# Starting offsets on thirteen cross-engine semaphores, with every wait on them shifted to match

A Trainium2 kernel in raw Bass, reviewed for correctness before it was run.

## The reference

~~~python
import numpy as np
import jax
import jax.numpy as jnp
def _softmax(x, axis=-1):
    return jax.nn.softmax(x, axis=axis)
def _gelu(x):
    return jax.nn.gelu(x, approximate=True)
def _silu(x):
    return jax.nn.silu(x)
def _sigmoid(x):
    return jax.nn.sigmoid(x)
def _layernorm(x, axis=-1, eps=1e-5):
    m = jnp.mean(x, axis=axis, keepdims=True)
    v = jnp.var(x, axis=axis, keepdims=True)
    return (x - m) / jnp.sqrt(v + eps)
def _scatter_add(tgt, idx, src, axis=0):
    return tgt.at[idx].add(src)
def _segment_sum(src, seg, n):
    return jax.ops.segment_sum(src, seg, n)
kernel_name = 'mk_conv_preact_d2_conv_nhwc96_ab3936'
def setup_inputs(seed: int = 0):
    np.random.seed(seed)
    _w = jnp.asarray
    def _rec_inputs():
        import jax
        import jax.numpy as jnp
        _gk = jax.random.key(seed)
        x = -0.0001538 + 1 * jax.random.normal(jax.random.fold_in(_gk, 1), (16, 64, 64, 96), jnp.float32)
        return x
    x = _rec_inputs()
    def _L0_conv_setup():
        import jax, jax.numpy as jnp
        import numpy as np
        UP = 2
        def _rect_1d(N, cutoff, edge_val):
            lo = int(N * cutoff // 2)
            hi = int(N - lo)
            r = np.ones(N, dtype=np.float32)
            r[lo + 1:hi] = 0.0
            if cutoff * N % 2 == 0:
                r[lo] = edge_val
                r[hi] = edge_val
            return r
        def _rect_mask_rfft(N, cutoff, edge_val):
            r = _rect_1d(N, cutoff, edge_val)
            m = r[:, None] * r[None, :]
            return jnp.asarray(m[:, :N // 2 + 1])
        def _upsample_rfft(x):
            B, C, H, W = x.shape
            z = jnp.zeros((B, C, H, UP, W, UP), x.dtype)
            z = z.at[:, :, :, 0, :, 0].set(x)
            xu = z.reshape(B, C, H * UP, W * UP)
            mask = _rect_mask_rfft(W * UP, 1.0 / UP, 1.0)
            xf = jnp.fft.rfft2(xu) * (UP * UP) * mask
            return jnp.fft.irfft2(xf, s=(H * UP, W * UP)).astype(x.dtype)
        def _lpf_rfft(x, cutoff=0.5):
            H, W = (x.shape[-2], x.shape[-1])
            mask = _rect_mask_rfft(W, cutoff, 0.5)
            xf = jnp.fft.rfft2(x) * mask
            return jnp.fft.irfft2(xf, s=(H, W)).astype(x.dtype)
        key = jax.random.key(seed)
        ks = jax.random.split(key, 6)
        B, H, W, dim = (16, 64, 64, 96)
        hidden = 4 * dim
        x = jax.random.normal(ks[0], (B, H, W, dim), jnp.float32)
        W1 = jax.random.normal(ks[1], (hidden, dim), jnp.float32) * 0.02
        b1 = jnp.zeros((hidden,), jnp.float32)
        W2 = jax.random.normal(ks[2], (dim, hidden), jnp.float32) * 0.02
        b2 = jnp.zeros((dim,), jnp.float32)
        init_coef = jnp.asarray([0.0169394634313126, 0.5, 0.3078363963999393], jnp.float32)
        coef = jnp.tile(init_coef[None, :], (hidden, 1))
        return {'x': x, 'W1': W1, 'b1': b1, 'W2': W2, 'b2': b2, 'coef': coef}
    _L0_conv_all = _L0_conv_setup()
    _L0_conv_in = {k: v for k, v in _L0_conv_all.items() if k in ('W1', 'b1', 'W2', 'b2', 'coef', )}
    del _L0_conv_all
    def _L1_conv_setup():
        import jax, jax.numpy as jnp
        import numpy as np
        def _mamba(u, W_in, conv_w, conv_b, W_x, W_dt, b_dt, A_log, D, W_out):
            Bsz, L, _ = u.shape
            d_inner, d_conv = conv_w.shape
            dt_rank = W_dt.shape[1]
            d_state = A_log.shape[1]
            xz = jnp.einsum('blc,ec->ble', u, W_in)
            xs, z = jnp.split(xz, 2, axis=-1)
            xp = jnp.pad(xs, ((0, 0), (d_conv - 1, 0), (0, 0)))
            xc = sum((xp[:, k:k + L, :] * conv_w[:, k] for k in range(d_conv))) + conv_b
            xc = jax.nn.silu(xc)
            dbc = jnp.einsum('bld,ed->ble', xc, W_x)
            dt = dbc[..., :dt_rank]
            Bm = dbc[..., dt_rank:dt_rank + d_state]
            Cm = dbc[..., dt_rank + d_state:]
            delta = jax.nn.softplus(jnp.einsum('blr,dr->bld', dt, W_dt) + b_dt)
            A = -jnp.exp(A_log)
            dA = jnp.exp(delta[..., None] * A)
            dBu = delta[..., None] * Bm[:, :, None, :] * xc[..., None]
            def step(h, inp):
                dA_t, dBu_t, C_t = inp
                h = dA_t * h + dBu_t
                y = jnp.einsum('bdn,bn->bd', h, C_t)
                return (h, y)
            h0 = jnp.zeros((Bsz, d_inner, d_state), u.dtype)
            _, ys = jax.lax.scan(step, h0, (jnp.swapaxes(dA, 0, 1), jnp.swapaxes(dBu, 0, 1), jnp.swapaxes(Cm, 0, 1)))
            y = jnp.swapaxes(ys, 0, 1) + xc * D
            y = y * jax.nn.silu(z)
            return jnp.einsum('bld,cd->blc', y, W_out)
        key = jax.random.key(seed)
        ks = jax.random.split(key, 8)
        B, H, W, d_model = (2, 96, 96, 96)
        d_state, d_conv, expand = (16, 3, 2)
        d_inner = expand * d_model
        dt_rank = -(-d_model // 16)
        x = jax.random.normal(ks[0], (B, H, W, d_model), jnp.float32)
        W_in = jax.random.normal(ks[1], (2 * d_inner, d_model), jnp.float32) * d_model ** (-0.5)
        conv_w = jax.random.normal(ks[2], (d_inner, d_conv), jnp.float32) * d_conv ** (-0.5)
        conv_b = jnp.zeros((d_inner,), jnp.float32)
        W_x = jax.random.normal(ks[3], (dt_rank + 2 * d_state, d_inner), jnp.float32) * d_inner ** (-0.5)
        W_dt = jax.random.normal(ks[4], (d_inner, dt_rank), jnp.float32) * dt_rank ** (-0.5)
        b_dt = jnp.log(jnp.expm1(jnp.full((d_inner,), 0.01, jnp.float32)))
        A_log = jnp.log(jnp.broadcast_to(jnp.arange(1, d_state + 1, dtype=jnp.float32), (d_inner, d_state)))
        D = jnp.ones((d_inner,), jnp.float32)
        W_out = jax.random.normal(ks[5], (d_model, d_inner), jnp.float32) * d_inner ** (-0.5)
        return {'x': x, 'W_in': W_in, 'conv_w': conv_w, 'conv_b': conv_b, 'W_x': W_x, 'W_dt': W_dt, 'b_dt': b_dt, 'A_log': A_log, 'D': D, 'W_out': W_out}
    _L1_conv_all = _L1_conv_setup()
    _L1_conv_in = {k: v for k, v in _L1_conv_all.items() if k in ('W_in', 'conv_w', 'conv_b', 'W_x', 'W_dt', 'b_dt', 'A_log', 'D', 'W_out', )}
    del _L1_conv_all
    return {
        "x": x,
        "L0_conv_W1": _L0_conv_in["W1"],
        "L0_conv_b1": _L0_conv_in["b1"],
        "L0_conv_W2": _L0_conv_in["W2"],
        "L0_conv_b2": _L0_conv_in["b2"],
        "L0_conv_coef": _L0_conv_in["coef"],
        "L1_conv_W_in": _L1_conv_in["W_in"],
        "L1_conv_conv_w": _L1_conv_in["conv_w"],
        "L1_conv_conv_b": _L1_conv_in["conv_b"],
        "L1_conv_W_x": _L1_conv_in["W_x"],
        "L1_conv_W_dt": _L1_conv_in["W_dt"],
        "L1_conv_b_dt": _L1_conv_in["b_dt"],
        "L1_conv_A_log": _L1_conv_in["A_log"],
        "L1_conv_D": _L1_conv_in["D"],
        "L1_conv_W_out": _L1_conv_in["W_out"],
    }
def reference(x, L0_conv_W1, L0_conv_b1, L0_conv_W2, L0_conv_b2, L0_conv_coef, L1_conv_W_in, L1_conv_conv_w, L1_conv_conv_b, L1_conv_W_x, L1_conv_W_dt, L1_conv_b_dt, L1_conv_A_log, L1_conv_D, L1_conv_W_out):
    import jax
    import jax.numpy as jnp
    def _L0_conv_ref(x, W1, b1, W2, b2, coef):
        import jax, jax.numpy as jnp
        import numpy as np
        UP = 2
        def _rect_1d(N, cutoff, edge_val):
            lo = int(N * cutoff // 2)
            hi = int(N - lo)
            r = np.ones(N, dtype=np.float32)
            r[lo + 1:hi] = 0.0
            if cutoff * N % 2 == 0:
                r[lo] = edge_val
                r[hi] = edge_val
            return r
        def _rect_mask_rfft(N, cutoff, edge_val):
            r = _rect_1d(N, cutoff, edge_val)
            m = r[:, None] * r[None, :]
            return jnp.asarray(m[:, :N // 2 + 1])
        def _upsample_rfft(x):
            B, C, H, W = x.shape
            z = jnp.zeros((B, C, H, UP, W, UP), x.dtype)
            z = z.at[:, :, :, 0, :, 0].set(x)
            xu = z.reshape(B, C, H * UP, W * UP)
            mask = _rect_mask_rfft(W * UP, 1.0 / UP, 1.0)
            xf = jnp.fft.rfft2(xu) * (UP * UP) * mask
            return jnp.fft.irfft2(xf, s=(H * UP, W * UP)).astype(x.dtype)
        def _lpf_rfft(x, cutoff=0.5):
            H, W = (x.shape[-2], x.shape[-1])
            mask = _rect_mask_rfft(W, cutoff, 0.5)
            xf = jnp.fft.rfft2(x) * mask
            return jnp.fft.irfft2(xf, s=(H, W)).astype(x.dtype)
        xc = jnp.transpose(x, (0, 3, 1, 2))
        xu = _upsample_rfft(xc)
        h = jnp.transpose(xu, (0, 2, 3, 1))
        h = h @ W1.T + b1
        h = coef[:, 0] + coef[:, 1] * h + coef[:, 2] * (h * h)
        h = h @ W2.T + b2
        hc = jnp.transpose(h, (0, 3, 1, 2))
        hl = _lpf_rfft(hc, cutoff=0.5)
        out = hl[:, :, ::2, ::2]
        return jnp.transpose(out, (0, 2, 3, 1))
    def _L1_conv_ref(x, W_in, conv_w, conv_b, W_x, W_dt, b_dt, A_log, D, W_out):
        import jax, jax.numpy as jnp
        import numpy as np
        def _mamba(u, W_in, conv_w, conv_b, W_x, W_dt, b_dt, A_log, D, W_out):
            Bsz, L, _ = u.shape
            d_inner, d_conv = conv_w.shape
            dt_rank = W_dt.shape[1]
            d_state = A_log.shape[1]
            xz = jnp.einsum('blc,ec->ble', u, W_in)
            xs, z = jnp.split(xz, 2, axis=-1)
            xp = jnp.pad(xs, ((0, 0), (d_conv - 1, 0), (0, 0)))
            xc = sum((xp[:, k:k + L, :] * conv_w[:, k] for k in range(d_conv))) + conv_b
            xc = jax.nn.silu(xc)
            dbc = jnp.einsum('bld,ed->ble', xc, W_x)
            dt = dbc[..., :dt_rank]
            Bm = dbc[..., dt_rank:dt_rank + d_state]
            Cm = dbc[..., dt_rank + d_state:]
            delta = jax.nn.softplus(jnp.einsum('blr,dr->bld', dt, W_dt) + b_dt)
            A = -jnp.exp(A_log)
            dA = jnp.exp(delta[..., None] * A)
            dBu = delta[..., None] * Bm[:, :, None, :] * xc[..., None]
            def step(h, inp):
                dA_t, dBu_t, C_t = inp
                h = dA_t * h + dBu_t
                y = jnp.einsum('bdn,bn->bd', h, C_t)
                return (h, y)
            h0 = jnp.zeros((Bsz, d_inner, d_state), u.dtype)
            _, ys = jax.lax.scan(step, h0, (jnp.swapaxes(dA, 0, 1), jnp.swapaxes(dBu, 0, 1), jnp.swapaxes(Cm, 0, 1)))
            y = jnp.swapaxes(ys, 0, 1) + xc * D
            y = y * jax.nn.silu(z)
            return jnp.einsum('bld,cd->blc', y, W_out)
        B, H, W, C = x.shape
        y = _mamba(x.reshape(B, H * W, C), W_in, conv_w, conv_b, W_x, W_dt, b_dt, A_log, D, W_out)
        return y.reshape(B, H, W, C)
    def _gn(v, G=32, eps=1e-5):
        B_, H_, W_, C_ = v.shape
        g = v.reshape(B_, H_, W_, G, C_ // G)
        m = jnp.mean(g, axis=(1, 2, 4), keepdims=True)
        s = jnp.var(g, axis=(1, 2, 4), keepdims=True)
        return ((g - m) / jnp.sqrt(s + eps)).reshape(v.shape)
    def _ln_c(v, eps=1e-6):
        m = jnp.mean(v, axis=-1, keepdims=True)
        s = jnp.var(v, axis=-1, keepdims=True)
        return (v - m) / jnp.sqrt(s + eps)
    def _ln_t(v, eps=1e-5):
        m = jnp.mean(v, axis=-1, keepdims=True)
        s = jnp.var(v, axis=-1, keepdims=True)
        return (v - m) / jnp.sqrt(s + eps)
    def _to_tokens(v):
        B_, H_, W_, C_ = v.shape
        return v.reshape(B_, H_ * W_, C_)
    def _from_tokens(t, like):
        return t.reshape(like.shape)
    x = x + _L0_conv_ref(_gn(x), L0_conv_W1, L0_conv_b1, L0_conv_W2, L0_conv_b2, L0_conv_coef)
    x = x + _L1_conv_ref(_gn(x), L1_conv_W_in, L1_conv_conv_w, L1_conv_conv_b, L1_conv_W_x, L1_conv_W_dt, L1_conv_b_dt, L1_conv_A_log, L1_conv_D, L1_conv_W_out)
    return x
_drawn_inputs = setup_inputs
def setup_inputs(seed=0):
    import zlib
    import numpy as np
    out = dict(_drawn_inputs(seed))
    spreads = {'L0_conv_b1': (0.0, 0.342),
     'L0_conv_b2': (0.0, 0.1),
     'L1_conv_conv_b': (0.0, 0.1),
     'L1_conv_b_dt': (-4.600166320800781, 0.6),
     'L1_conv_D': (1.0, 0.2)}
    factors = {}
    for name, (base, spread) in spreads.items():
        noise = np.random.default_rng([zlib.crc32(name.encode()), seed]).standard_normal(out[name].shape)
        drawn = base * np.exp(spread * noise) if base else spread * noise
        out[name] = jnp.asarray(drawn.astype(out[name].dtype))
    for name, factor in factors.items():
        out[name] = (out[name] * factor).astype(out[name].dtype)
    return out
~~~

## The kernel before

This version passed the check below.

Parts that the change does not touch are left out, as marked.

~~~python
from contextlib import ExitStack
import numpy as np
import concourse.bass as bass
from concourse import mybir
F32 = mybir.dt.float32
BF16 = mybir.dt.bfloat16
ALU = mybir.AluOpType
ACT = mybir.ActivationFunctionType
NS, HH, WW, C = 16, 64, 64, 96
L = HH * WW
GROUP = 3
HID = 384
NF = HID // 128
GW, GH = 100, 98
NB = GW // 4
BC = 4 * GH
DI, DSTATE, RANK = 192, 16, 6
T = 512
NC8 = L // T
NJ, NQ = DI // 32, DSTATE // 4
NU = NJ * NQ
XB_H = 8
LEAD = 2
# ... lines 24 to 55 left out
def build(nc, A):
    ctx = ExitStack()
    with ctx:
        def sb(name, shape, dt=F32):
            return ctx.enter_context(nc.sbuf_tensor(name, shape, dt))
        def ps(name, shape):
            return ctx.enter_context(nc.psum_tensor(name, shape, F32))
        def sem(name):
            return ctx.enter_context(nc.semaphore(name))
        t1_d = nc.dram_tensor("t1_scratch", [NS, GW, HH * C], F32, kind="Internal").ap()
        v2_d = nc.dram_tensor("v2_scratch", [NS, HH, GW, C], F32, kind="Internal").ap()
        x1_d = nc.dram_tensor("x1_scratch", [NS, C, L], F32, kind="Internal").ap()
        dl_d = nc.dram_tensor("delta_scratch", [2, DI, T], F32, kind="Internal").ap()
        du_d = nc.dram_tensor("deltax_scratch", [2, DI, T], F32, kind="Internal").ap()
# ... lines 70 to 169 left out
        dve_xcs = sem("dve_xcs")
        pe_z = sem("pe_z")
        act_tz = sem("act_tz")
        dve_zs = sem("dve_zs")
        pe_dbc = sem("pe_dbc")
        act_dbc = sem("act_dbc")
# ... lines 176 to 184 left out
        pe_b = sem("pe_b")
        pe_c = sem("pe_c")
        act_c = sem("act_c")
        act_a = sem("act_a")
        dve_bu = sem("dve_bu")
        dve_h = sem("dve_h")
        dve_stt = sem("dve_stt")
        pool_hc = sem("pool_hc")
        pe_red = sem("pe_red")
        dve_y = sem("dve_y")
        pe_out = sem("pe_out")
        act_out = sem("act_out")
        out_st = [sem("out_st0"), sem("out_st1")]
        xtok = A["x"].rearrange("s h w c -> s (h w) c")
        otok = A["out"].rearrange("s h w c -> s (h w) c")
        def tok(ap, s, t0_, n):
            v = ap[bass.ds(val(s), 1), t0_:t0_ + n, :].rearrange("o t c -> (o t) c")
            return v.rearrange("(i p) c -> p i c", p=128)
        loads = [
# ... lines 204 to 222 left out
        N_FREE = len(loads) - 3
        PRE = [merged(0, 0, 1), merged(0, 1, 1), merged(1, 1, 1)]
        FULL = merged(1, 1, 1)
        TAIL = [merged(1, 1, 0), merged(1, 0, 0), []]
        SETUP_STEPS = 2
        N_SETUP = 15
# ... lines 229 to 231 left out
        LOOPS = NS - len(TAIL)
        UF = len(FULL)
# ... lines 234 to 236 left out
        class Count:
# ... lines 238 to 248 left out
            __rmul__ = __mul__
        def val(v):
            return v.multiples[v.m] + v.c if isinstance(v, Count) else v
        class Steps:
            def __init__(self, plan, base, s):
                self.plan, self.base, self.s = plan, base, s
                self.at = {st: i for i, (_, st) in enumerate(plan)}
            def done(self, eng, i):
                wait(eng, pe_conv, self.base + i + 1)
            def freed(self, eng, i):
                wait(eng, cb_free[i % 2], self.half(i))
            def freed_all(self, eng, steps):
                for p in range(2):
                    same = [i for i in steps if i % 2 == p]
                    if same:
                        self.freed(eng, max(same))
            def half(self, i):
                if isinstance(self.base, int):
                    return (self.base + i) // 2 + 1
                return self.s * (UF // 2) + (base_full // 2 + i // 2 + 1)
        def run(eng, loop, multiples, unit_fn, step_fn, begin_fn, a_fn, c_fn):
            for it, plan in enumerate(PRE):
                st = Steps(plan, starts[it], it - len(PRE))
                begin_fn(st)
                for i in range(len(plan)):
                    step_fn(st, i)
            for k in range(LEAD):
                for n in range(NU):
                    a_fn(0, k, n)
            def iteration(s, plan, base, last):
                st = Steps(plan, base, s)
                begin_fn(st)
                i = 0
                for k in range(NC8):
                    for n in range(NU):
                        unit_fn(s, k, n)
                        ka = k + LEAD
                        if ka < NC8:
                            a_fn(s, ka, n)
                        elif not last:
                            a_fn(s + 1, ka - NC8, n)
                        while i < len(plan) and plan[i][0] <= k * NU + n:
                            step_fn(st, i)
                            i += 1
                    c_fn(s, k)
            with loop(0, LOOPS) as sample:
                s = Count({m: eng.snap(sample * m) if m > 1 else sample for m in multiples})
                iteration(s, FULL, s * UF + base_full, False)
            base = base_tail
            for t, plan in enumerate(TAIL):
                iteration(LOOPS + t, plan, base, t == len(TAIL) - 1)
                base += len(plan)
        def wait(eng, sm, v):
            if not isinstance(v, int) or v > 0:
                eng.wait_ge(sm, val(v))
                if eng is nc.sync and isinstance(v, Count):
                    eng.sem_inc(sp_passed, 1)
        def lagged(G, k, n):
            return G * NU + (max(n, 0) if k == 0 else n)
        def stage_sample(st, name):
            return st.s + {"S": 3, "W": 2, "D": 1}[name[0]]
        MULT = {
            "sp": [1, 8, 24, 64, 96, UF // 2, 128, 192, UF, 208, 256],
            "pe": [2, 4, 5, 8, 16, 24, 32, 64, 80, 96, UF // 2, 128, 192, UF],
            "act": [1, 5, 8, 16, 24, 32, 64, UF // 2, 128, 192, UF, 208, 256],
            "dve": [1, 2, 4, 5, 8, 16, 24, 32, 96, 97, UF // 2, 128, 192, UF, 256],
            "pool": [1, 16, 24, 32, UF // 2, 192, UF],
        }
        block = ctx.enter_context(nc.Block())
        @block.sync
        def _(sp):
            for dst, src in loads[:N_FREE]:
                sp.dma_start(dst, src).then_inc(ld_w, 16)
            wait(sp, zset, 3)
            for dst, src in loads[N_FREE:]:
                sp.dma_start(dst, src).then_inc(ld_w, 16)
            def load_xb(st, b):
                x = stage_sample(st, "S")
                sp.dma_start(xb[:, b % 2], tok(xtok, x, b * T, T)).then_inc(xb_ld[b % 2], 16)
            def load_t1(st, m):
                w = stage_sample(st, "W")
                src = t1_d[bass.ds(val(w), 1)].rearrange("o w f -> (o w f)").rearrange(
                    "(i p c) -> p i c", p=128, c=C)[:, 5 * m:5 * m + 5, :]
                sp.dma_start(t1r[:, m % 2], src).then_inc(t1_ld[m % 2], 16)
            def load_rr(st, m):
                d = stage_sample(st, "D")
                src = v2_d[bass.ds(val(d), 1), 4 * m:4 * m + 4].rearrange("o h w c -> (o h) w c").rearrange(
                    "h w c -> w h c")
                sp.dma_start(rr[:, m % 2], src).then_inc(rr_ld[m % 2], 16)
            def load_xp(st, k):
                d = stage_sample(st, "D")
                sp.dma_start(xp[:, k % 2], tok(xtok, d, k * T, T)).then_inc(xp_ld[k % 2], 16)
            def begin(st):
                if not st.plan:
                    return
                wait(sp, pe_conv, st.base)
                if ("ST", 0) in st.at:
                    load_xb(st, 0)
                    load_xb(st, 1)
                if ("WG", 0) in st.at:
                    w = stage_sample(st, "W")
                    for p in range(2):
                        wait(sp, t1_st[p], (w + 1) * 64)
                    load_t1(st, 0)
                    load_t1(st, 1)
                if ("DG", 0) in st.at:
# ... lines 355 to 360 left out
            def step(st, i):
                name, b = st.plan[i][1][:2]
                if name == "SB":
                    x = stage_sample(st, "S")
                    st.freed_all(sp, [i, st.at[("SA", b)]])
                    dst = t1_d[bass.ds(val(x), 1), :, b * XB_H * C:(b + 1) * XB_H * C].rearrange(
                        "o w f -> (o w) f")
                    sp.dma_start(dst, t1s[:, b % 2].rearrange("p h c -> p (h c)"))\
# ... lines 369 to 377 left out
                if name == "W_dn":
                    w = stage_sample(st, "W")
                    st.freed(sp, i)
                    dst = v2_d[bass.ds(val(w), 1), :, 4 * b:4 * b + 4, :].rearrange("o h w c -> (o h) (w c)")
                    sp.dma_start(dst, v2s[:, b % 2]).then_inc(v2_st[b % 2], 16)
                if name == "D_xt" and b + 2 < NC8:
# ... lines 384 to 390 left out
                if name == "D_hi":
                    d = stage_sample(st, "D")
                    st.freed_all(sp, [i, st.at[("D_lo", b)]])
                    dst = x1_d[bass.ds(val(d), 1), :, b * T:(b + 1) * T].rearrange("o c t -> (o c) t")
                    sp.dma_start(dst, x1s[:, b % 2]).then_inc(x1_st[b % 2], 16)
            def a_part(s, k, n):
                G = s * NC8 + k
                if n == 0:
                    for p in range(2):
                        wait(sp, x1_st[p], (s + 1) * 64)
                    wait(sp, pe_out, G - 2)
                    src = x1_d[bass.ds(val(s), 1), :, k * T:(k + 1) * T].rearrange("o c t -> (o c) t")
                    sp.dma_start(x1c[:, k % 4], src).then_inc(x1c_ld[k % 4], 16)
                if n == 21:
# ... lines 405 to 407 left out
                    sp.dma_start(dl_d[k % 2].rearrange("(t p) f -> p t f", p=C), t0[:, :, :])\
                        .then_inc(dl_st, 16)
                    wait(sp, dve_sp, G * 3 + 3)
                    sp.dma_start(du_d[k % 2].rearrange("(t p) f -> p t f", p=C), t1[:, :, :])\
                        .then_inc(du_st, 16)
            def spread(s, k):
                G = s * NC8 + k
                wait(sp, dl_st, (G + 1) * 16)
                wait(sp, act_a, (G - 1) * NU)
                for r in range(4):
                    sp.dma_start(rep_d[32 * r:32 * r + 32, k % 2],
                                 dl_d[k % 2].rearrange("(j p) f -> p j f", p=32))\
                        .then_inc(rd_ld[k % 2], 16)
                wait(sp, du_st, (G + 1) * 16)
                wait(sp, dve_bu, (G - 1) * (NU // 2))
                for r in range(4):
                    sp.dma_start(rep_u[32 * r:32 * r + 32, k % 2],
                                 du_d[k % 2].rearrange("(j p) f -> p j f", p=32))\
                        .then_inc(ru_ld[k % 2], 16)
            def a_with_spread(s, k, n):
                a_part(s, k, n)
                if n == 23:
                    spread(s, k)
            def c_part(s, k):
                G = s * NC8 + k
                wait(sp, act_out, G + 1)
                sp.dma_start(tok(otok, s, k * T, T), os_[:, k % 2]).then_inc(out_st[k % 2], 16)
            run(nc.sync, nc.sync.Fori, MULT["sp"], lambda s, k, n: None, step, begin, a_with_spread, c_part)
            for p in range(2):
                wait(sp, out_st[p], NS * NC8 // 2 * 16)
                wait(sp, rd_ld[p], NS * NC8 // 2 * 64)
                wait(sp, ru_ld[p], NS * NC8 // 2 * 64)
        @block.tensor
        def _(pe):
            wait(pe, ld_w, 16 * len(loads))
            wait(pe, setup_v, 5)
            for f in range(NF):
                mm = pe.matmul(cb[0:C, 0, 0:C], g2[:, 0, f, 0:C], g2[:, 1, f, 0:C], start=(f == 0), stop=(f == NF - 1))
            mm.then_inc(pe_conv, 1)
            for f in range(NF):
                mm = pe.matmul(cb[0:C, 1, 0:1], w2t[:, f, :], fcst[:, f:f + 1], start=(f == 0), stop=(f == NF - 1))
            mm.then_inc(pe_conv, 1)
            wait(pe, setup_v, N_SETUP)
            wait(pe, setup_a, 3)
            def step(st, i):
                name, b = st.plan[i][1][:2]
                bank = cb[:, i % 2]
                x = stage_sample(st, name)
                at = st.at
                made = {"W_f": [("W_up", b), ("WG", 0)], "W_2": [("W_f", b, f) for f in range(NF)],
                        "W_dn": [("W_2", b)], "D_lo": [("D_xt", b)], "D_hi": [("D_xt", b)]}.get(name, [])
                st.freed_all(pe, [i - 2] + [at[m] for m in made])
                if name == "ST":
                    wait(pe, xb_ld[b % 2], x * 64 + (b // 2 + 1) * 16)
                    for j in range(4):
                        mm = pe.transpose(bank[0:C, 128 * j:128 * j + 128], xb[:, b % 2, j, :], ident[:, :])
                elif name in ("SA", "SB"):
                    mm = pe.matmul(bank[0:GW, 0:4 * C], up_w[:, int(name == "SB"), :],
                                   xb[:, b % 2].rearrange("p i c -> p (i c)"), start=True, stop=True)
                elif name in ("SG1", "DG1"):
                    v = int(name == "DG1")
                    wait(pe, dve_d if v else dve_s, x * (5 if v else 4) + 1 + v)
                    mm = pe.matmul(bank[0:C, 0:1], gavg[:, :], mv[:, v, 0:1], start=True, stop=True)
                elif name in ("SG2", "DG2"):
                    v = int(name == "DG2")
                    wait(pe, dve_d if v else dve_s, x * (5 if v else 4) + 3 + v)
                    mm = pe.matmul(bank[0:C, 0:1], gavg[:, :], vv[:, v:v + 1], start=True, stop=True)
                elif name == "WG":
                    wait(pe, dve_s, x * 4 + 4)
# ... lines 477 to 521 left out
            def unit(s, k, n):
                G = s * NC8 + k
# ... lines 524 to 527 left out
                if n == 0 or (j == 4 and q + 1 < NQ):
                    qb = 0 if n == 0 else q + 1
                    wait(pe, dve_bu, G * (NU // 2) + 3 * qb)
                    pe.matmul(pb[:, :], selb[:, qb, :], bc3[:, k % 4, :], start=True, stop=True).then_inc(pe_b, 1)
                if j == 0:
                    wait(pe, act_c, G * NQ + q)
                    wait(pe, act_out, G)
                    if q == 2:
                        wait(pe, act_dbc, (G + 2) * 3 + 2 if not (isinstance(G, int) and G + 3 > NS * NC8)
                             else NS * NC8 * 3)
                    pe.matmul(pm[:, :], selb[:, NQ + q, :], bc3[:, k % 4, :], start=True, stop=True).then_inc(pe_c, 1)
                if n >= RLAG:
                    reduce(s, k, n - RLAG)
                if n == 6:
                    zproj(s, k)
            RLAG = 3
            def reduce(s, k, n):
                G = s * NC8 + k
                q, j = n // NJ, n % NJ
                if n == 0:
                    wait(pe, dve_y, G * 3)
                wait(pe, pool_hc, G * NU + n + 1)
                pe.matmul(py[32 * (j % 3):32 * (j % 3) + 32, j // 3, :], rsel[:, :], hc[:, n % 4, :],
                          start=(q == 0), stop=(q == NQ - 1)).then_inc(pe_red, 1)
            def zproj(s, k):
                G = s * NC8 + k
# ... lines 554 to 556 left out
                for t in range(2):
                    mm = pe.matmul(px[0:C, t, :], win[:, DI + C * t:DI + C * t + C], xn[0:C, k % 4, 2:T + 2],
                                   start=True, stop=True)
                mm.then_inc(pe_z, 1)
            def a_part(s, k, n):
                G = s * NC8 + k
                if n == 1:
                    wait(pe, act_xn, G + 1)
                    wait(pe, dve_sp, G * 3)
                    wait(pe, dve_zs, G - 2)
                    for t in range(2):
                        d = slice(C * t, C * t + C)
                        pe.matmul(px[0:C, t, :], tapw[0:C + 1, 2, d], xn[0:C + 1, k % 4, 2:T + 2], start=True, stop=False)
                        pe.matmul(px[0:C, t, :], tapw[0:C, 1, d], xn[0:C, k % 4, 1:T + 1], start=False, stop=False)
                        mm = pe.matmul(px[0:C, t, :], tapw[0:C, 0, d], xn[0:C, k % 4, 0:T], start=False, stop=True)
                    mm.then_inc(pe_x, 1)
                if n == 8:
                    wait(pe, dve_xcs, G + 1)
                    wait(pe, act_dbc, G * 3)
                    wait(pe, act_c, (G - 2) * NQ + 2)
                    for t in range(2):
                        mm = pe.matmul(pm[0:C, :], wx[:, t, :], xcs[:, k % 4, t, :], start=(t == 0), stop=(t == 1))
                    mm.then_inc(pe_dbc, 1)
                if n == 13:
                    wait(pe, act_dbc, G * 3 + 1)
                    wait(pe, dve_zs, G - 1)
                    for t in range(2):
                        mm = pe.matmul(px[0:C, t, :], wdt[:, C * t:C * t + C], dbc[:, :], start=True, stop=True)
                    mm.then_inc(pe_dt, 1)
            def c_part(s, k):
                G = s * NC8 + k
                for n in range(NU - RLAG, NU):
                    reduce(s, k, n)
                wait(pe, dve_y, G * 3 + 3)
                wait(pe, act_c, G * NQ + 4)
                for b in range(4):
                    tb = slice(128 * b, 128 * b + 128)
                    o = pm[:, C * b:C * b + C]
                    for t in range(2):
                        pe.matmul(o, yy[:, t, tb], wo[:, t, :], start=(t == 0), stop=False)
                    mm = pe.matmul(o, x1c[:, k % 4, tb], ident[0:C, 0:C], start=False, stop=True)
                mm.then_inc(pe_out, 1)
            run(nc.tensor, nc.tensor.Fori, MULT["pe"], unit, step, lambda st: None, a_part, c_part)
        @block.scalar
        def _(act):
            wait(act, ld_w, 16 * len(loads))
            act.activation(selb[:, 0:NQ, :].rearrange("p q m -> p (q m)"), av[0:C, 0, :], ACT.Copy).then_inc(setup_a, 1)
            act.activation(selb[:, NQ:2 * NQ, :].rearrange("p q m -> p (q m)"), av[0:C, 1, :], ACT.Copy).then_inc(setup_a, 1)
            act.activation(nega[:, :, :], nega[:, :, :], ACT.Exp).then_inc(setup_a, 1)
            wait(act, setup_v, N_SETUP)
            def step(st, i):
                key = st.plan[i][1]
                name, b = key[:2]
                bank = cb[:, i % 2]
                x = stage_sample(st, name)
                out = None
                if name in ("SA", "SB"):
                    par = int(name == "SB")
                    if par == 0:
                        wait(act, t1_st[b % 2], x * 64 + (b // 2) * 16)
                    out = t1s[:, b % 2].rearrange("p (i r) c -> p i r c", r=2)[:, :, par, :]
                    src = bank[0:GW, 0:4 * C].rearrange("p (i c) -> p i c", i=4)
                elif name == "W_up":
                    out, src = xu[:, b % 2, :], bank[0:C, 0:BC]
                elif name == "W_dn":
                    wait(act, v2_st[b % 2], x * (16 * (13 - b % 2)) + (b // 2) * 16)
                    out, src = v2s[:, b % 2, :], bank[0:HH, 0:4 * C]
                if out is not None:
                    st.done(act, i)
                    act.activation(out, src, ACT.Copy).then_inc(cb_free[i % 2], 1)
                elif name == "W_f":
                    f = key[2]
                    st.done(act, i)
                    if b == 0 and f == 0:
                        st.freed(act, st.at[("WG", 0)])
                    act.activation(g2[:, b % 2, f, :], bank[:, 0:BC], ACT.Square, bias=b1a[:, f:f + 1])\
                        .then_inc(cb_free[i % 2], 1)
                elif name in ("D_lo", "D_hi"):
                    hf = int(name == "D_hi")
                    st.done(act, i)
# ... lines 637 to 643 left out
            def unit(s, k, n):
                G = s * NC8 + k
                q, j = n // NJ, n % NJ
                if n == 0:
                    wait(act, rd_ld[k % 2], s * (4 * 64) + (k // 2 + 1) * 64)
                wait(act, dve_h, lagged(G, k, n - 3))
                act.activation(av[:, n % 4, :], rep_d[:, k % 2, j, :], ACT.Exp, scale=nega[:, q, j:j + 1])\
                    .then_inc(act_a, 1)
                if j == 1:
                    wait(act, pe_c, G * NQ + q + 1)
                    wait(act, pool_hc, lagged(G, k, NJ * (q - 1)))
                    act.activation(cs[:, q % 2, :], pm[:, :], ACT.Copy).then_inc(act_c, 1)
                if n == 9:
                    wait(act, pe_z, G + 1)
                    wait(act, dve_xcs, G + 3 if not (isinstance(G, int) and G + 3 > NS * NC8) else NS * NC8)
                    act.activation(t2[:, :, :], px[0:C, :, :], ACT.Tanh, scale=0.5).then_inc(act_tz, 1)
            def a_part(s, k, n):
                G = s * NC8 + k
                if n == 0:
                    if k == 0:
# ... lines 664 to 666 left out
                        wait(act, act_gn, s + 1)
                        wait(act, pe_z, G - 2)
                        act.activation(xn[0:C, 0, 0:2], zero2[:, :], ACT.Copy).then_inc(act_halo, 1)
                    else:
                        wait(act, act_xn, G)
                        wait(act, pe_z, G - 2)
                        act.activation(xn[0:C, k % 4, 0:2], xn[0:C, (k - 1) % 4, T:T + 2], ACT.Copy).then_inc(act_halo, 1)
                    wait(act, x1c_ld[k % 4], s * 32 + (k // 4 + 1) * 16)
                    wait(act, act_halo, G + 1)
                    act.activation(xn[0:C, k % 4, 2:T + 2], x1c[:, k % 4, :], ACT.Identity,
                                   bias=gna[:, 1:2], scale=gna[:, 0:1]).then_inc(act_xn, 1)
                if n == 4:
                    wait(act, pe_x, G + 1)
                    wait(act, dve_sp, G * 3)
                    wait(act, dve_zs, G - 2)
                    act.activation(t2[:, :, :], px[0:C, :, :], ACT.Tanh, scale=0.5).then_inc(act_tx, 1)
                if n == 10:
                    wait(act, pe_dbc, G + 1)
                    wait(act, pe_dt, G)
                    wait(act, dve_bc, G * 2)
                    act.activation(dbc[0:C, :], pm[0:C, :], ACT.Copy).then_inc(act_dbc, 1)
                    wait(act, pe_c, (G - 2) * NQ)
                    act.activation(bc3[0:32, k % 4, :], pm[0:32, :], ACT.Copy).then_inc(act_dbc, 1)
                if n == 12:
                    wait(act, dve_bc, G * 2 + 1)
                    act.activation(bc3[32:64, k % 4, :], t1[32:64, 0, :], ACT.Copy).then_inc(act_dbc, 1)
                if n == 15:
                    wait(act, pe_dt, G + 1)
                    wait(act, dl_st, G * 16)
                    wait(act, du_st, G * 16)
                    act.activation(t0[:, :, :], px[0:C, :, :], ACT.Abs).then_inc(act_sp, 1)
                    wait(act, act_sp, G * 3 + 1)
                    wait(act, dve_bc, G * 2 + 2)
                    act.activation(t1[:, :, :], t0[:, :, :], ACT.Exp, scale=-1.0).then_inc(act_sp, 1)
                    wait(act, act_sp, G * 3 + 2)
                    act.activation(t0[:, :, :], t1[:, :, :], ACT.Ln, bias=1.0).then_inc(act_sp, 1)
            def c_part(s, k):
                G = s * NC8 + k
                wait(act, pe_out, G + 1)
                wait(act, out_st[k % 2], s * 64 + (k // 2) * 16)
                act.activation(os_[:, k % 2].rearrange("p b c -> p (b c)"), pm[:, 0:4 * C], ACT.Copy).then_inc(act_out, 1)
            run(nc.scalar, nc.scalar.Fori, MULT["act"], unit, step, lambda st: None, a_part, c_part)
        @block.vector
        def _(dve):
            dve.memset(wx[:, :, :], 0.0).then_inc(zset, 1)
            dve.memset(wdt[:, :], 0.0).then_inc(zset, 1)
            dve.memset(xn[C:C + 1, :, :], 1.0)
            dve.memset(dbc[C:C + 1, :], 1.0)
            dve.memset(mhalf[:, :], -0.5)
            dve.memset(zero2[:, :], 0.0).then_inc(zset, 1)
            wait(dve, ld_w, 16 * len(loads))
            n_set = [0]
            def setup(ins):
                n_set[0] += 1
                ins.then_inc(setup_v, 1)
                wait(dve, setup_v, n_set[0])
            for f in range(NF):
                setup(dve.tensor_scalar(g2[:, 1, f, 0:C], w2t[:, f, :], coef[:, f, 1:2], None, ALU.mult))
            setup(dve.tensor_tensor(fcst[:, :], b1t[:, :], coef[:, :, 1], ALU.mult))
            setup(dve.tensor_tensor(fcst[:, :], fcst[:, :], coef[:, :, 0], ALU.add))
            for f in range(NF):
                setup(dve.tensor_scalar(w2c[:, f, :], w2t[:, f, :], coef[:, f, 2:3], None, ALU.mult))
            for t in range(3):
                setup(dve.tensor_tensor(tapw[0:C, t, :].rearrange("p (a b) -> p a b", a=2),
                                        win[:, 0:DI].rearrange("p (a b) -> p a b", a=2),
                                        bu[0:C, 0, :, t:288:3], ALU.mult))
            setup(dve.tensor_scalar(wx[:, :, :], wx[:, :, :], 0.5, None, ALU.mult))
            setup(dve.tensor_scalar(wo[:, :, :], wo[:, :, :], 0.5, None, ALU.mult))
            setup(dve.tensor_scalar(dhalf[:, :], dhalf[:, :], 0.5, None, ALU.mult))
            wait(dve, setup_a, 3)
            setup(dve.tensor_scalar(nega[:, :, :], nega[:, :, :], -1.0, None, ALU.mult))
            wait(dve, pe_conv, 2)
            dve.tensor_copy(wlin[:, :], cb[0:C, 0, 0:C]).then_inc(cb_free[0], 1)
            dve.tensor_tensor(cbase[:, :], cb[0:C, 1, 0:1], b2t[:, :], ALU.add).then_inc(cb_free[1], 1)
            assert n_set[0] == N_SETUP
            def step(st, i):
                name, b = st.plan[i][1][:2]
                bank = cb[:, i % 2]
                x = stage_sample(st, name)
# ... lines 746 to 753 left out
                elif name in ("SG1", "DG1"):
                    v = int(name == "DG1")
                    sm, c0 = (dve_d, x * 5 + 1) if v else (dve_s, x * 4)
                    st.done(dve, i)
                    dve.tensor_copy(mg[:, v:v + 1], bank[0:C, 0:1]).then_inc(fr, 1)
                    st.freed(dve, i)
                    dve.tensor_tensor(dm[:, v:v + 1], mv[:, v, 0:1], mg[:, v:v + 1], ALU.subtract).then_inc(sm, 1)
                    wait(dve, sm, c0 + 2)
                    dve.scalar_tensor_tensor(out=vv[:, v:v + 1], in0=dm[:, v:v + 1], scalar=dm[:, v:v + 1],
                                             in1=mv[:, v, 1:2], op0=ALU.mult, op1=ALU.add).then_inc(sm, 1)
                elif name in ("SG2", "DG2"):
                    v = int(name == "DG2")
                    sm, c0, pl, gn = (dve_d, x * 5 + 1, pool_d, gn1) if v else (dve_s, x * 4, pool_s, gnx)
                    st.done(dve, i)
                    dve.tensor_scalar(ve[:, v:v + 1], bank[0:C, 0:1], 1e-5, None, ALU.add).then_inc(fr, 1)
                    wait(dve, pl, x + 1)
                    dve.scalar_tensor_tensor(out=gn[:, 1:2], in0=mg[:, v:v + 1], scalar=-1.0, in1=gn[:, 0:1],
                                             op0=ALU.mult, op1=ALU.mult).then_inc(sm, 1)
                elif name == "WG":
                    wait(dve, dve_s, x * 4 + 4)
# ... lines 774 to 803 left out
            def product(s, k, m):
                G = s * NC8 + k
# ... lines 806 to 808 left out
                if j == 0:
                    wait(dve, pe_b, G * NQ + q + 1)
                wait(dve, pool_hc, lagged(G, k, 2 * (m - 3)))
                dve.tensor_tensor(bu[:, m % 4], rep_u[:, k % 2, j:j + 2, :],
                                  pb[:, None, :].broadcast_to([128, 2, T]), ALU.mult).then_inc(dve_bu, 1)
            def unit(s, k, n):
                G = s * NC8 + k
                q, j = n // NJ, n % NJ
                m = n // 2
                if n == 0:
                    if k == 0:
                        wait(dve, dve_stt, G * (NU // 2) + s)
                        wait(dve, dve_h, G * NU)
                        dve.memset(state[:, :, :], 0.0).then_inc(dve_stt, 1)
                    product(s, k, 0)
                if n % 2 == 0 and m + 1 < NU // 2:
                    product(s, k, m + 1)
                wait(dve, act_a, G * NU + n + 1)
                if n == 0:
                    wait(dve, dve_stt, G * (NU // 2) + s + 1)
                if n % 2 == 0:
                    wait(dve, dve_bu, G * (NU // 2) + m + 1)
                h = bu[:, m % 4, n % 2, :]
                dve.tensor_tensor_scan(h, av[:, n % 4, :], h, state[:, q, j:j + 1], ALU.mult, ALU.add)\
                    .then_inc(dve_h, 1)
                if n % 2 == 1:
                    wait(dve, dve_h, G * NU + n + 1)
                    dve.tensor_copy(state[:, q, j - 1:j + 1], bu[:, m % 4, :, T - 1]).then_inc(dve_stt, 1)
                if n == 11:
                    wait(dve, act_tz, G + 1)
                    dve.scalar_tensor_tensor(out=zs[:, :, :], in0=t2[:, :, :], scalar=1.0, in1=px[0:C, :, :],
                                             op0=ALU.add, op1=ALU.mult).then_inc(dve_zs, 1)
            def a_part(s, k, n):
                G = s * NC8 + k
# ... lines 843 to 845 left out
                                             op0=ALU.add, op1=ALU.mult).then_inc(dve_xcs, 1)
                if n == 11:
                    wait(dve, act_dbc, G * 3 + 2)
                    wait(dve, du_st, G * 16)
                    dve.tensor_tensor(t1[32:64, 0, :], dbc[0:32, :], bc3[0:32, k % 4, :], ALU.subtract)\
                        .then_inc(dve_bc, 1)
                if n == 13:
                    wait(dve, act_dbc, G * 3 + 3)
                    dve.tensor_tensor(bc3[64:96, k % 4, :], t1[32:64, 0, :], bc3[32:64, k % 4, :], ALU.subtract)\
                        .then_inc(dve_bc, 1)
                if n == 16:
                    wait(dve, act_sp, G * 3 + 2)
                    wait(dve, dve_zs, G - 1)
                    dve.tensor_scalar(t2[:, :, :], t1[:, :, :], 1.0, 1.0, ALU.add, ALU.subtract).then_inc(dve_sp, 1)
                if n == 20:
                    wait(dve, pool_sp, G * 2 + 2)
                    dve.scalar_tensor_tensor(out=t0[:, :, :], in0=px[0:C, :, :], scalar=0.0, in1=t2[:, :, :],
                                             op0=ALU.max, op1=ALU.add).then_inc(dve_sp, 1)
                    wait(dve, dve_sp, G * 3 + 2)
                    dve.scalar_tensor_tensor(out=t1[:, :, :], in0=t0[:, :, :], scalar=0.5, in1=xcs[:, k % 4],
                                             op0=ALU.mult, op1=ALU.mult).then_inc(dve_sp, 1)
            def c_part(s, k):
                G = s * NC8 + k
                wait(dve, pe_red, (G + 1) * NU)
                wait(dve, pe_out, G)
                for t in range(2):
                    dve.scalar_tensor_tensor(out=yy[:, t, :], in0=xcs[:, k % 4, t, :], scalar=dhalf[:, t:t + 1],
                                             in1=py[0:C, t, :], op0=ALU.mult, op1=ALU.add).then_inc(dve_y, 1)
                wait(dve, dve_zs, G + 1)
                wait(dve, dve_y, G * 3 + 2)
                dve.tensor_tensor(yy[:, :, :], yy[:, :, :], zs[:, :, :], ALU.mult).then_inc(dve_y, 1)
            run(nc.vector, nc.vector.Fori, MULT["dve"], unit, step, lambda st: None, a_part, c_part)
        @block.gpsimd
        def _(pool):
            wait(pool, zset, 3)
            def step(st, i):
                name = st.plan[i][1][0]
                if name in ("SG2", "DG2"):
                    v = int(name == "DG2")
                    x = stage_sample(st, name)
                    st.freed(pool, i)
                    if v:
                        wait(pool, act_gn, x)
                    gn = gn1 if v else gnx
                    pool.tensor_tensor(gn[:, 0:1], ve[:, v:v + 1], mhalf[:, :], ALU.pow)\
                        .then_inc(pool_d if v else pool_s, 1)
            def unit(s, k, n):
                G = s * NC8 + k
                q, j = n // NJ, n % NJ
                if j == 0:
                    wait(pool, act_c, G * NQ + q + 1)
                wait(pool, dve_h, G * NU + n + 1)
                wait(pool, pe_red, lagged(G, k, n - 3))
                pool.tensor_tensor(hc[:, n % 4, :], bu[:, n // 2 % 4, n % 2, :], cs[:, q % 2, :], ALU.mult)\
                    .then_inc(pool_hc, 1)
            def a_part(s, k, n):
                G = s * NC8 + k
                if n == 17:
                    wait(pool, dve_sp, G * 3 + 1)
                    pool.tensor_tensor(t2[:, :, :], t2[:, :, :], t1[:, :, :], ALU.subtract).then_inc(pool_sp, 1)
                if n == 18:
                    wait(pool, pool_sp, G * 2 + 1)
                    wait(pool, act_sp, G * 3 + 3)
                    pool.tensor_tensor(t2[:, :, :], t0[:, :, :], t2[:, :, :], ALU.subtract).then_inc(pool_sp, 1)
            run(nc.gpsimd, nc.gpsimd.Fori, MULT["pool"], unit, step, lambda st: None, a_part, lambda s, k: None)
def resampling():
    k = np.arange(-31, 32)
    def up(n):
        j, w = np.arange(n)[:, None], np.arange(64)[None, :]
# ... lines 915 to 928 left out
def selectors():
# ... lines 930 to 934 left out
    rsel = np.tile(np.eye(32, dtype=np.float32), (4, 1))
    return sel.reshape(96, -1), rsel
def kernel(**inputs):
# ... lines 938 to 957 left out
    aps = {k[3:]: nc.dram_tensor(k, a.shape, mybir.dt.from_np(a.dtype), kind="ExternalInput").ap()
           for k, a in arrays.items()}
    aps["out"] = nc.dram_tensor("out", (NS, HH, WW, C), F32, kind="ExternalOutput").ap()
# ... lines 961 to 964 left out
~~~

## The change

The loop body is emitted once with register-valued waits, so on its first trip many "buffer is free" waits ask for a count of zero. This version gives each such semaphore a starting credit: its producing engine adds 1 (16 for the output-store semaphores) at the head of its stream. The `wait` helper adds the same credit to every target, so each wait still stands for the same number of real completions. No wait on these semaphores then asks for zero, and the data path is unchanged.

~~~diff
--- before.py
+++ after.py
@@ -297,11 +297,22 @@
             base = base_tail
             for t, plan in enumerate(TAIL):
                 iteration(LOOPS + t, plan, base, t == len(TAIL) - 1)
                 base += len(plan)
+        primes = {
+            "sp": [(out_st[0], 16), (out_st[1], 16)],
+            "pe": [(pe_out, 1), (pe_z, 1), (pe_c, 1), (pe_red, 1)],
+            "act": [(act_c, 1), (act_out, 1)],
+            "dve": [(dve_bu, 1), (dve_zs, 1), (dve_y, 1), (dve_h, 1), (dve_stt, 1)],
+            "pool": [(pool_hc, 1)],
+        }
+        primed = {sm.name: n for row in primes.values() for sm, n in row}
+        def prime(eng, name):
+            for sm, n in primes[name]:
+                eng.sem_inc(sm, n)
         def wait(eng, sm, v):
             if not isinstance(v, int) or v > 0:
-                eng.wait_ge(sm, val(v))
+                eng.wait_ge(sm, val(v + primed.get(sm.name, 0)))
                 if eng is nc.sync and isinstance(v, Count):
                     eng.sem_inc(sp_passed, 1)
         def lagged(G, k, n):
             return G * NU + (max(n, 0) if k == 0 else n)
@@ -316,8 +327,9 @@
         }
         block = ctx.enter_context(nc.Block())
         @block.sync
         def _(sp):
+            prime(sp, "sp")
             for dst, src in loads[:N_FREE]:
                 sp.dma_start(dst, src).then_inc(ld_w, 16)
             wait(sp, zset, 3)
             for dst, src in loads[N_FREE:]:
@@ -438,8 +450,9 @@
                 wait(sp, rd_ld[p], NS * NC8 // 2 * 64)
                 wait(sp, ru_ld[p], NS * NC8 // 2 * 64)
         @block.tensor
         def _(pe):
+            prime(pe, "pe")
             wait(pe, ld_w, 16 * len(loads))
             wait(pe, setup_v, 5)
             for f in range(NF):
                 mm = pe.matmul(cb[0:C, 0, 0:C], g2[:, 0, f, 0:C], g2[:, 1, f, 0:C], start=(f == 0), stop=(f == NF - 1))
@@ -598,8 +611,9 @@
                 mm.then_inc(pe_out, 1)
             run(nc.tensor, nc.tensor.Fori, MULT["pe"], unit, step, lambda st: None, a_part, c_part)
         @block.scalar
         def _(act):
+            prime(act, "act")
             wait(act, ld_w, 16 * len(loads))
             act.activation(selb[:, 0:NQ, :].rearrange("p q m -> p (q m)"), av[0:C, 0, :], ACT.Copy).then_inc(setup_a, 1)
             act.activation(selb[:, NQ:2 * NQ, :].rearrange("p q m -> p (q m)"), av[0:C, 1, :], ACT.Copy).then_inc(setup_a, 1)
             act.activation(nega[:, :, :], nega[:, :, :], ACT.Exp).then_inc(setup_a, 1)
@@ -707,8 +721,9 @@
                 act.activation(os_[:, k % 2].rearrange("p b c -> p (b c)"), pm[:, 0:4 * C], ACT.Copy).then_inc(act_out, 1)
             run(nc.scalar, nc.scalar.Fori, MULT["act"], unit, step, lambda st: None, a_part, c_part)
         @block.vector
         def _(dve):
+            prime(dve, "dve")
             dve.memset(wx[:, :, :], 0.0).then_inc(zset, 1)
             dve.memset(wdt[:, :], 0.0).then_inc(zset, 1)
             dve.memset(xn[C:C + 1, :, :], 1.0)
             dve.memset(dbc[C:C + 1, :], 1.0)
@@ -876,8 +891,9 @@
                 dve.tensor_tensor(yy[:, :, :], yy[:, :, :], zs[:, :, :], ALU.mult).then_inc(dve_y, 1)
             run(nc.vector, nc.vector.Fori, MULT["dve"], unit, step, lambda st: None, a_part, c_part)
         @block.gpsimd
         def _(pool):
+            prime(pool, "pool")
             wait(pool, zset, 3)
             def step(st, i):
                 name = st.plan[i][1][0]
                 if name in ("SG2", "DG2"):
~~~

## The check

The check is the build for the chip, then a run in the instruction-level simulator with its race detector on. The run must end, and the outputs must be finite and agree with the reference within bounds. The ways it can end:

A. it passes
B. a data race: two accesses to the same memory (SBUF, PSUM or DRAM) that nothing orders, a PSUM bank conflict among them
C. a semaphore race: a wait that different increments can meet, or an increment or clear that is not ordered with a wait and can change what the wait sees
D. deadlock or hang: instructions wait on each other for ever, whether the build finds the cycle, the simulator stops, or the run times out
E. NaN or inf turns up in an output or on the way
F. wrong values: finite, but they differ from the reference by more than the check allows
G. a read of memory that was never written or still holds another tile's data, or an access out of bounds
H. the build refuses the kernel: no space, an operand or instruction that the hardware rules do not allow, or a check of the builder such as low-precision accumulation
I. the chip stops the program with an error

## The review, before the run

The diff moves no data, so buffers, PSUM banks, shapes, dtypes and numerics are as in the version that passed. What remains is semaphore arithmetic, the ordering of the new increments, and whether the builder accepts them.

**Producer of each primed semaphore.** A credit from a foreign engine could be unordered with the real increments.
- `pe_out`, `pe_z`, `pe_c` and `pe_red` are raised only by matmuls in the tensor block.
- `act_c` and `act_out` are raised only by activations.
- `dve_bu`, `dve_zs`, `dve_y`, `dve_h` and `dve_stt` are raised only by VectorE instructions.
- `pool_hc` is raised only by the gpsimd multiply.
- `out_st` is raised only by DMAs issued from SP.

In each case `prime(...)` is the first statement of the producer's block, so the credit precedes every later increment in program order. It claims no completion, so a sequencer increment is sound here.

**Offset applied everywhere.** Every visible wait on these semaphores goes through `wait`, which now calls `val(v + primed.get(sm.name, 0))`. The skip test still looks at the unshifted `v`, so an integer `v <= 0` emits nothing and that stays correct. A `Count` already takes integer addition (`G * NU + n`), and only its constant changes, so no new entry in `MULT` is needed.

**Totals** (128 chunks).
- `out_st[p]`: 16 + 64·16 = 1040. The final wait is 1024 + 16 = 1040.
- `pe_out`: 1 + 128 = 129. The largest wait, `G + 1`, becomes 129.
- `pe_red`: 1 + 128·24 = 3073. `(G + 1) * NU` becomes 3073.
- `dve_stt`: 1 + 16·(1 + 96) = 1553. The largest visible wait, in the last sample at k = 0, stays below that.
- `act_c` and `pe_c`: 1 + 512. The last waits, `G*NQ+4` and `G*NQ+q+1`, become 513.
- `dve_y`: 1 + 384. `G*3+3` becomes 385.

No wait exceeds what is produced, so no hang is added through a count that is never reached. None is weakened either.

**First trip.** Waits that asked for zero now ask for the credit alone. Examples are `wait(act, dve_h, lagged(G, k, n - 3))` for n ≤ 3, `wait(pe, act_out, G)`, `wait(dve, pe_out, G)` and `wait(sp, pe_out, G - 2)` at G = 2. Each producer posts its credit before its first own wait, so no cycle can form.

**Place of least trust: `(out_st[0], 16)`.** This semaphore mixes a sequencer increment with DMA increments. The Trainium skill's DMA page advises a dedicated semaphore that is zero at first DMA use, and waits in multiples of 16. The multiples hold: targets are 16, 32, and so on up to 1040.

Ambiguity would need a DMA increment to stand in for the credit. The first `c_part` wait on ACT asks for 16. The first store on that parity is issued only after `wait(sp, act_out, G + 1)`, which follows that ACT wait. At k = 2 the target 32 needs the credit and the whole first store.

Only one store per parity is in flight, because `os_[:, k % 2]` is rewritten only after the previous store's count. The increments are therefore totally ordered, and the advice is broken in letter only. A strict builder rule against mixing is the residual risk.

**Builder surface.** `sem_inc` was already used on SP for `sp_passed`. It is now used on all five engines and with 16. `sm.name` must exist on the handle, which was created with a name. Shifted register expressions are the same kind as those already emitted.

**Hidden lines.** A direct `wait_ge` on a primed semaphore in an omitted part would be one count too weak. Every visible wait uses the helper, so this is unlikely.

Chances: A 0.82, B 0.02, C 0.05, D 0.03, E 0.005, F 0.01, G 0.005, H 0.05, I 0.01.

Forecast: A.

## The result

The version passed the check.

## Which parts matter

Each of these was run through the same check:

- the change without its part at lines 320 to 320 (from `for dst, src in loads[:N_FREE]:`) of the kernel before: deadlocked ("DeadlockException: Deadlock detected! / simulate(): machine quiescent with 12 timeline(s) still parked — deadlock: /   core 0 I-11944: parked on SemWait { wait: SyncWait { sync_type: semaphore, id: 166, ant_name: Some("out_st0"), wait_mode: sem_ge_reg, wait_value: None, wait_reg: Some("Activation_tmp_11941") }, receive_overhead_ns: 8 }")
- the change without its part at lines 442 to 442 (from `wait(pe, ld_w, 16 * len(loads))`) of the kernel before: deadlocked ("DeadlockException: Deadlock detected! / simulate(): machine quiescent with 7 timeline(s) still parked — deadlock: /   core 0 I-11669: parked on SemWait { wait: SyncWait { sync_type: semaphore, id: 138, ant_name: Some("pe_z"), wait_mode: sem_ge_reg, wait_value: None, wait_reg: Some("Activation_tmp_11666") }, receive_overhead_ns: 8 }")

## Why

By the code, the pass rests on three things together: each credit comes from the engine that owns the semaphore, it is posted before anything else that engine does, and every visible wait that is emitted on it is raised by the credit. Both runs with one `prime` call removed deadlock, so at least one credit in each of those two calls carries weight.

**The shift.** `eng.wait_ge(sm, val(v + primed.get(sm.name, 0)))` raises the target, while the guard `v > 0` still tests the unshifted value. An integer target of zero or less is skipped. A `Count` target is always emitted, so a first-trip zero becomes the bare credit. Someone must therefore supply that credit.

**`out_st` credit.** On the first loop trip at k = 0, ACT reaches `wait(act, out_st[k % 2], s * 64 + (k // 2) * 16)`. The target is 0 + 16 = 16. After that wait, ACT issues the copy into `os_` that raises `act_out`. SP issues the store that raises `out_st0` only after `wait(sp, act_out, G + 1)`.
- With the credit, ACT passes at once.
- Without it, ACT waits for a store that stands behind ACT's own later copy. The run without `prime(sp, "sp")` deadlocks with the Activation engine parked on `out_st0`, in mode `sem_ge_reg`.

**`pe_z` credit.** The prologue calls `a_fn` with G = 0 and 1, so `wait(act, pe_z, G - 2)` is skipped there. On the first loop trip at k = 0, n = 0, `a_fn` runs with ka = 2, G = 2. The target is 0 + 1 = 1.
- ACT raises `act_xn` for the third time only after this wait.
- On PE, `a_part` at n = 1 has `wait(pe, act_xn, G + 1)`, a target of 3. The first `zproj`, which raises `pe_z`, comes later, at n = 6.
- Without the credit, ACT waits for `zproj` and PE waits for ACT before reaching it. The run without `prime(pe, "pe")` deadlocks with Activation parked on `pe_z`.

**Totals.** `out_st[p]` ends at 16 + 64·16 = 1040, and SP's closing wait is 1024 + 16 = 1040. `pe_out` ends at 129 against a largest target of 129. `pe_red` ends at 3073 against 3073, and `dve_y` at 385 against 385. The offsets cancel exactly, so once the credit is posted no visible wait stands for fewer or more real completions than before.

**Ordering of the credit.** The visible increments of each primed semaphore sit in the block that primes it, and `prime` is that block's first statement. For `out_st`, ACT rewrites `os_[:, k % 2]` only after the previous store of that parity has fully counted, so at most one store per semaphore is in flight. The race detector accepted the mix of a sequencer increment and DMA increments.

**Slips that could fail the check (not run).** Adding the credit without shifting the waits would let `wait(sp, act_out, G + 1)` pass one copy early, so SP could store `os_` before it is written. Priming from a different engine than the producer could leave the credit unordered with the real increments, which is the kind of fault that ending C names.

**Not settled.** Removing the credits of ACT, VectorE or GpSimd was not run. By the code, a missing ACT credit should also stall, because `wait(pe, act_out, G)` at G = 0 would ask for 1. The version before passed with zero targets, so the runs do not show that the scheme was needed. Which of the four PE credits besides `pe_z` matter was not tested separately.

## On a chip

The pass does not show how a chip treats a DMA semaphore that already holds 16 at its first DMA: the Trainium skill's page "DMA: Bandwidth & Descriptors" asks for a dedicated semaphore at 0 then, and `out_st` departs from that. The code keeps one store per parity in flight and waits only for multiples of 16, which meets the rest of that rule but not the part about starting at 0. No chip run is shown.

## The review in hindsight

The forecast was right. The deciding steps were the check that each credit is the first statement in its producer's own block, and the comparison of totals with last waits. The choice of `(out_st[0], 16)` as the place of least trust was also sound: the review worked out that the first ACT wait asks for 16 and that the first store follows that wait. The first run with a part removed deadlocks on exactly this semaphore.

One real slip does not affect the outcome. The review puts the largest `dve_stt` wait "in the last sample at k = 0". The line `wait(dve, dve_stt, G * (NU // 2) + s + 1)` stands under `if n == 0`, outside `if k == 0`, so it is emitted for every chunk. Its largest target is at G = 127, s = 15: 1540 + 1 = 1541, still below 1553.

The review's "no cycle can form" was right for the first-trip waits, since each credit is posted before its producer's first wait. What happens without a credit, as in the chain from `pe_z` through `act_xn`, was not needed for that argument.

## What to carry to other kernels

When waits are shifted by a starting credit, check both halves together: every wait moved by the same amount, and the credit actually posted. Here a missing `prime` call deadlocked both runs tried. Check that the credit comes from the semaphore's own producer before its first increment, and compare the final total with the last wait. For a semaphore that DMAs issued from SP also raise, check that only one transfer is in flight on it, or that each wait counts all those in flight, as the waits on `ld_w` do, and that every target is the credit plus full increments. The documented rule for the chip asks for 0 at its first DMA, so a credit on such a semaphore stays unproven there.
